# Grouped-query attention with rotary embedding and a gated low-rank residual

A Trainium2 kernel in raw Bass, and a series of changes to it. Each change is traced through the code, then its result is given.

The kernel normalises x, transposes it, projects q, k and v, applies the rotary step and runs attention over eight groups of four heads, with a tanh-gated dense and low-rank term beside it. PE fills the projection banks in the order of `PJ`, and `emptied(n)` gives the ACT or DVE count that frees the bank of entry n again. During the steps of `MIXED`, PE also issues the first group's row-maximum scores, which ACT and DVE reduce entry by entry. For each half, DVE multiplies by cosine and sine, Pool adds the two products, ACT casts the high part and Pool subtracts to get the low part. Counting semaphores such as `pj_full`, `rotated`, `part1` and `sm_full` order the engines.

## The inputs

The reference program's inputs, by name, type and shape:

~~~text
L0_attn_x: float32 [1, 1024, 512]
L0_attn_wq: float32 [512, 512]
L0_attn_bq: float32 [512]
L0_attn_wk: float32 [512, 128]
L0_attn_bk: float32 [128]
L0_attn_wv: float32 [512, 128]
L0_attn_bv: float32 [128]
L0_ffn_W: float32 [512, 512]
L0_ffn_b: float32 [512]
L0_ffn_A: float32 [8, 512, 16]
L0_ffn_B: float32 [8, 16, 512]
L0_ffn_p_scores: float32 [8]
~~~

## The kernel

This version passes the check below. Parts that the changes do not touch are left out, as marked.

~~~python
from contextlib import ExitStack
import numpy as np
import concourse.bass as bass
from concourse import mybir
from concourse.alu_op_type import AluOpType as ALU
F32 = mybir.dt.float32
BF16 = mybir.dt.bfloat16
F32R = mybir.dt.float32r
ACT = mybir.ActivationFunctionType
AX = mybir.AxisListType
P = 128
S = 1024
E = 512
H, KV = 32, 8
D = E // H
REP = H // KV
NT = S // P
NE = E // P
HALF = S // 2
TH = NT // 2
CHUNKS = H // KV
RANK = 128
PARTS, PART_BUFS, FIRST = 2, 3, 3
Q_SLOTS = (0, 0, 1)
K_SLOTS = (0, 1, 0)
ROWS = 64
KR = D * len(Q_SLOTS)
KM = KR + 2
SLOT_DMAS = 2 * len(Q_SLOTS)
VC = 32
PB = 4
ROW_ORDER = [j // 2 + (D // 2) * (j % 2) for j in range(D)]
PARTNER = [i ^ 4 for i in range(32)]
C_CLAMP, EPS_LN, EPS_M = 0.5, 1e-5, 1e-6
PJ = ([("xT", t, "act") for t in range(4)]
      + [("k", 0, "dve"), ("xT", 4, "act"), ("xT", 5, "act"), ("q", (0, 0), "dve"), ("xT", 6, "act"), ("xT", 7, "act"),
         ("k", 1, "dve"), ("q", (0, 1), "dve")]
      + [("rows of q", h, "act") for h in range(REP)]
      + [("v", 0, "dve"), ("rows of k", 1, "act"), ("rows of d", 0, "act")])
MIXED = [("q", (1, 0), 4), ("v", 1, 0), ("q", (1, 1), 4), ("u", 0, 3), ("q", (2, 0), 3), ("u", 1, 3), ("q", (2, 1), 3),
         ("z", 0, 3), ("q", (3, 0), 2), ("z", 1, 2), ("q", (3, 1), 2), ("z", 2, 3)]
WT_HIGH = {("u", 0, 0): 2, ("u", 0, 1): 3, ("q", (2, 0), 0): 0, ("q", (2, 0), 1): 1}
B_HIGH = ("u", 0, 2)
WT_LOW = {("u", 0, 2): 2, ("u", 1, 1): 3}
for _kind, _i, _rows in MIXED:
    if _kind == "z":
        PJ += [("m", _i, "act")] + ([("m", _i + 1, "act")] if _i == 2 else [])
    PJ += [(_kind, _i, "act" if (_kind, _i) == ("u", 1) else "dve")]
    if (_kind, _i) == ("z", 0):
        PJ += [("max0", 0, "act")]
PJ_AT = {(kind, i): n for n, (kind, i, _) in enumerate(PJ)}
def emptied(n):
    who = PJ[n][2]
    return who, sum(w == who for _, _, w in PJ[:n + 1])
ST_PER, SM_PER = 66, 66
MAX1_AT, MAX0_AT = 9, 41
OUT1_AT, OUT0_AT = 18, 50
LOWEST = -3.0e38
BURST, LAG = 3, 2
BURSTS = -(-REP * NT // BURST)
BLOCKS = 2 + 3 * (NT - 2) // 2
CUTS = ((0, 0, 384), (0, 384, HALF), (1, 0, 256), (1, 256, HALF))
assert BLOCKS == BURSTS
def st_score(g, s, h):
    i = 4 * s + h
    return ST_PER * g + i + (i >= MAX1_AT) + (i >= MAX0_AT)
def st_max1(g):
    return ST_PER * g + MAX1_AT
def st_max0(g):
    return ST_PER * g + MAX0_AT + 1
def block_parts(b):
    if b in (0, BLOCKS - 1):
        return [(0 if b == 0 else NT - 1, 0, HALF)]
    two, third = (b - 1) // 3, (b - 1) % 3
    return [(1 + 2 * two + kt, a, z) for kt, a, z in ((CUTS[0],), CUTS[1:3], CUTS[3:])[third]]
def blocks_through(g, s):
    kt = s % NT
    return 2 * BLOCKS * g + BLOCKS * (s // NT) + (1 + (3 * kt + 1) // 2 if kt < NT - 1 else BLOCKS)
def sm_base(g):
    return 64 + SM_PER * g
def sm_score(g, j):
    return sm_base(g) + j + (1 if j >= OUT1_AT else 0) + (1 if j >= OUT0_AT else 0)
def sm_out1(g):
    return sm_base(g) + OUT1_AT
def sm_out0(g):
    return sm_base(g) + OUT0_AT + 1
LAST = KV - 1
PAIRED = (0, 2, 1, 3)
LAST_RING, LAST_MAX1 = 4, 8
BANK_C, BANK_Z, BANK_M = 2, (3, 0), 1
LAST_BANK_M = (4, "out1", 5, 6, "out0", 7, "tail")
SPLITS = {4: ((0, 1), (2,)), 5: ((3, 4), ()), 6: ((5, 6), (7, 8, 9))}
PIECE_U, PIECE_B = 2 * NE, 2 * NE + 1
PART_PAIRS = ((0, 0), (0, 1), (1, 0))
LATE_UNITS = {0: [(4, 0), (4, 1), (4, 2)], 1: [(4, 3), (4, NE), (5, 0)], 2: [(5, 1), (5, 2), (5, 3)],
              3: [(5, NE), (6, 0), (6, 1)], 4: [(6, 2), (6, 3), (6, NE)], 5: [(7, 0), (7, 1), (7, 2)],
              6: [(7, 3), (7, NE)]}
def last_score(s, k):
    i = 4 * s + k
    return i + (i >= LAST_MAX1)
def last_values(s):
    return 2 * BLOCKS * LAST + (s // 2 + 1 if s < 2 * NT - 2 else s - NT + 2)
def build(nc, x, wq, wk, wv, biases, bv, wT, b, A, B, p_sc, cosT, sinT, ident, identb, ones, out):
    ctx = ExitStack()
    with ctx:
        def sb(name, shape, dt=F32):
            return ctx.enter_context(nc.sbuf_tensor(name, shape, dt))
        def sem(name):
            return ctx.enter_context(nc.semaphore(name))
        with nc.sbuf_tensor("x_high_parts", [P, 2 * NE * HALF], F32R) as x_high_parts:
# ... lines 111 to 114 left out
        with nc.sbuf_tensor("in_front_of_wq", [P, wq_at], F32):
            with nc.sbuf_tensor("wq_high", [P, NE, E], F32R) as wq_high:
# ... lines 117 to 119 left out
        def piece(start, *shape):
            letters = "abcd"[:len(shape)]
            return arena[:, start:start + int(np.prod(shape))].rearrange(
                f"p ({' '.join(letters)}) -> p {' '.join(letters)}", **dict(zip(letters, shape)))
# ... lines 124 to 131 left out
        with nc.sbuf_tensor("x_low_parts", [P, 2 * NE * HALF], F32R) as x_low_parts:
# ... lines 133 to 136 left out
        with nc.sbuf_tensor("wT_low_parts", [P, NE, E], F32R) as wT_low_parts:
            pass
        wT_sb = sb("wT_sb", [P, NE, E])
        with nc.sbuf_tensor("a_u_parts", [P, 2, E], F32R) as a_u_parts:
# ... lines 141 to 143 left out
        with nc.sbuf_tensor("wk_sb", [P, NE, P], F32) as wk_sb:
            pass
        with nc.sbuf_tensor("k_first", [P, HALF], F32R) as k_first:
            pass
        heads0 = sb("heads0", [P, HALF])
        with nc.sbuf_tensor("wT_high3", [P, E], F32R) as wT_high3:
# ... lines 150 to 153 left out
        with nc.sbuf_tensor("a_low_parts", [P, NE, RANK], F32R) as a_low:
            pass
        A_sb = sb("A_sb", [P, NE, RANK])
        with nc.sbuf_tensor("b_low_parts", [RANK, E], F32R) as b_low:
            pass
        B_sb = sb("B_sb", [RANK, E])
        with nc.sbuf_tensor("u_high_parts", [RANK, HALF], F32R) as u_high_part:
# ... lines 161 to 164 left out
        with nc.sbuf_tensor("in_front_of_wT", [P, TH - 1, E], F32):
            with nc.sbuf_tensor("wT_high2", [P, E], F32R) as wT_high2:
# ... lines 167 to 170 left out
        def part(n, which):
            if n < FIRST:
                return qA[:, n // 2, 2, 2 * (n % 2) + which, :]
            return parts[:, n % PART_BUFS, which, :].bitcast(F32R)
        with nc.sbuf_tensor("put_col", [P, 2 * (1 + REP) * P], F32R) as put_cols:
            put_col = put_cols[:, :].rearrange("p (k h m) -> p k h m", k=PARTS, m=P)
        with nc.sbuf_tensor("relus", [P, 2, HALF], F32) as relus:
            with nc.sbuf_tensor("wq_low", [P, 2, NE, P], F32R) as wq_low:
# ... lines 179 to 181 left out
        with nc.sbuf_tensor("in_front_of_B", [P, 2, E], F32):
            with nc.sbuf_tensor("b_high_parts", [RANK, E], F32R) as b_high:
                pass
        m_sb = sb("m_sb", [P, 3, E])
        def rotated_at(n):
            return m_sb[:, 0, :] if n == 0 else rot[:, n % 2, :]
        difference = m_sb[:, 1, :]
        def difference_part(which):
            return qA[:, FIRST // 2, 2, 2 * (FIRST % 2) + which, :]
# ... lines 191 to 196 left out
        def wT_high(c):
            if c < 2:
                return wq_high[:, :, c * P:(c + 1) * P]
            return (wT_high2, wT_high3)[c - 2][:, :].rearrange("p (c n) -> p c n", c=NE)
        def by_columns(a):
            return a.rearrange("p (c n) -> p c n", c=NE)
# ... lines 203 to 224 left out
        sm = ctx.enter_context(nc.psum_tensor("sm", [P, 4, HALF], F32))
        st = ctx.enter_context(nc.psum_tensor("st", [P, 3, HALF], F32))
        oT = ctx.enter_context(nc.psum_tensor("oT", [P, HALF], F32))
        def last_bank(n):
            return sm[:, BANK_C, :] if n % LAST_RING == 3 else st[:, n % LAST_RING, :]
        def pj(n):
            return oT[:, :] if n % 4 == 3 else st[:, n % 4, :]
# ... lines 232 to 271 left out
        def late_part(n, which):
            place, slot = 1 + n // 5, 2 * (n % 5) + which
            if slot < 2 * REP:
                return qA[:, slot // REP, place, slot % REP, :]
            return kA[:, place, (slot - 2 * REP) * HALF:(slot - 2 * REP + 1) * HALF]
        def late_piece(n):
            if n < 2 * NE:
                return wT_sb[:, n - NE, :]
            return uT[:, HALF:S] if n == PIECE_U else B_sb[:, :]
        def dense(t):
            return z_sb[:, t, :] if t < TH else late_gate[:, t - TH, :]
        LATE = (KV - 1) * REP * D
# ... lines 284 to 308 left out
            def maxima_row(g, half):
                base = ROWS * (g % 2)
                sp.dma_start(qA[base + KR:base + KM, half, g // 2, :, :].bitcast(F32)
                             .rearrange("p h (r c) -> p (h r) c", c=P),
                             maxT[:, half, :].bitcast(F32)).then_inc(max_in, 16)
            def low_maxima(half):
                for part in range(2):
                    sp.dma_start(qA[KR + part:KR + part + 1, half, 0, 2:4, :].bitcast(F32)
                                 .rearrange("p h (r c) -> p (h r) c", c=P),
                                 maxT[16 * part + 8:16 * part + 16, half, :].bitcast(F32)).then_inc(low_max, 16)
# ... lines 319 to 327 left out
            def first_rows(n, half):
                for slot in sorted(range(len(Q_SLOTS)), key=lambda k: Q_SLOTS[k]):
                    sp.wait_ge((part1, part2)[Q_SLOTS[slot]], n + 1)
                    sp.dma_start(q_first[slot * D:(slot + 1) * D, half, :, :].bitcast(F32),
                                 part(n, Q_SLOTS[slot])[0:ROWS, :].bitcast(F32)).then_inc(first_put[half], 16)
# ... lines 333 to 400 left out
        def _(pool):
            for n, v in enumerate((-0.5, 0.5, -1.0, 0.0)):
                pool.memset(consts[:, n:n + 1], v).then_inc(const_set, 1)
            pool.memset(vg[:, :, :, D + 1:VC], 0.0).then_inc(const_set, 1)
            pool.memset(vg[:, :, :, D:D + 1], 2.0).then_inc(const_set, 1)
            pool.memset(kA[:, :, :].bitcast(F32), -1.0).then_inc(ones_set, 1)
            pool.wait_ge(const_set, 6)
            def put_columns(k):
                to = wq_rows if k < 2 else wq_high_rows
                for odd in range(2):
                    pool.tensor_copy(to[:, k, odd], wq_came[:, k, odd]).then_inc(wq_put, 1)
            def low_columns(k):
                for odd in range(2):
                    pool.tensor_tensor(wq_low_rows[:, k - 2, odd], wq_came[:, k, odd],
                                       wq_high_rows[:, k, odd].bitcast(F32), ALU.subtract).then_inc(wq_low_done, 1)
            for t in range(NT):
                pool.wait_ge(mean_var, t + 1)
                pool.tensor_scalar(mv[:, t, 1:2], mv[:, t, 1:2], EPS_LN, None, ALU.add).then_inc(eps_added, 1)
                pool.wait_ge(eps_added, t + 1)
                pool.tensor_tensor(rstd[:, t:t + 1], mv[:, t, 1:2], consts[:, 0:1], ALU.pow).then_inc(rstd_done, 1)
                if t == TH:
                    pool.wait_ge(wq0_in, 16)
# ... lines 423 to 437 left out
            def rope_sum(n):
                pool.wait_ge(sin_mul, n + 1)
                pool.tensor_tensor(rotated_at(n), rotated_at(n), swp[:, n % 2, :], ALU.add).then_inc(rotated, 1)
            def low_part(n):
                pool.wait_ge(part1, n + 1)
                pool.tensor_tensor(part(n, 1), rotated_at(n), part(n, 0).bitcast(F32),
                                   ALU.subtract).then_inc(part2, 1)
            def low_of_tokens(hh):
                pool.wait_ge(x_high_done, hh + 1)
                for c in range(NE):
                    pool.tensor_tensor(x_low[:, hh, c, :], xT[:, hh, c, :], x_high[:, hh, c, :].bitcast(F32),
                                       ALU.subtract).then_inc((x_low0_done, x_low1_done)[hh], 1)
            def maxima(half, count, filled, emptied_by):
                if count <= 2:
                    pool.wait_ge(sm_free, filled)
                else:
                    pool.wait_ge(max_both, filled)
                if emptied_by is not None:
                    pool.wait_ge(*emptied_by)
                pool.tensor_tensor(maxp[:, half, 0:16], row_top[:, half, :], consts[:, 3:4].broadcast_to((P, 16)),
                                   ALU.add).then_inc(max_hi, 1)
                pool.wait_ge(max_hi, count)
                pool.tensor_tensor(maxp[:, half, 16:32], row_top[:, half, :], maxp[:, half, 0:16],
                                   ALU.subtract).then_inc(max_parts, 1)
            rope_sum(0)
            for n in range(len(halves) - 2):
                low_part(n)
                if (halves[n]) == ("k", 1):
                    pool.tensor_tensor(difference, rotated_at(0), rotated_at(n), ALU.subtract).then_inc(diff_done, 1)
                if halves[n] == ("q", (0, 1)):
                    pool.wait_ge(pj_full, PJ_AT["rows of d", 0] + 1)
                    pool.wait_ge(wq_put, 2 * CHUNKS)
                    low_columns(2)
                    low_columns(3)
                    pool.wait_ge(a_high_done, 1)
                    pool.tensor_tensor(a_low[:, :, :], A_sb[:, :, :], a_high.bitcast(F32),
                                       ALU.subtract).then_inc(a_low_done, 1)
                    pool.wait_ge(pj_full, PJ_AT["q", (1, 0)] + 1)
                    low_of_tokens(0)
                if halves[n] == ("q", (1, 0)):
                    pool.wait_ge(pj_full, PJ_AT["q", (1, 1)] + 1)
                    low_of_tokens(1)
                if halves[n] == ("q", (1, 1)):
                    for k, c in enumerate((0, 1)):
                        pool.wait_ge(wT_high_done, 3 + k)
                        pool.tensor_tensor(by_columns(wT_low_parts[:, c, :]), by_columns(wT_sb[:, c, :]),
                                           wT_high(c).bitcast(F32), ALU.subtract).then_inc(wT_low_pool, 1)
                    pool.wait_ge(b_high_done, 1)
                    pool.tensor_tensor(b_low[:, :], B_sb[:, :], b_high[:, :].bitcast(F32),
                                       ALU.subtract).then_inc(b_low_done, 1)
                if halves[n] == ("q", (2, 0)):
                    maxima(0, 1, 32, None)
                if n < len(halves) - 3:
                    rope_sum(n + 1)
                if (halves[n]) == ("k", 1):
                    pool.wait_ge(diff_hi, 1)
                    pool.tensor_tensor(difference_part(1), difference, difference_part(0).bitcast(F32),
                                       ALU.subtract).then_inc(diff_lo, 1)
            def split(n):
                rope_sum(n)
                low_part(n)
            def gamma(t):
                pool.wait_ge(norm_done, 2 * t + (3 if t == 2 else 2))
                pool.tensor_tensor(gam[:, t, :], norms[:, t, :], consts[:, 1:2].broadcast_to((P, 2)),
                                   ALU.pow).then_inc(pow_step, 1)
                pool.wait_ge(pow_step, 4 * t + 1)
                pool.tensor_scalar(gam[:, t, 1:2], gam[:, t, 1:2], EPS_M, None, ALU.add).then_inc(pow_step, 1)
                pool.wait_ge(pow_step, 4 * t + 2)
                pool.tensor_tensor(gam[:, t, 1:2], gam[:, t, 1:2], consts[:, 2:3], ALU.pow).then_inc(pow_step, 1)
                pool.wait_ge(pow_step, 4 * t + 3)
                pool.tensor_tensor(gam[:, t, 0:1], gam[:, t, 0:1], gam[:, t, 1:2], ALU.mult).then_inc(pow_step, 1)
                pool.wait_ge(pow_step, 4 * t + 4)
                pool.tensor_scalar(gam[:, t, 0:1], gam[:, t, 0:1], C_CLAMP, 1.0, ALU.mult,
                                   ALU.min).then_inc(gamma_done, 1)
            def group_values(g):
                cols = slice(g * D, (g + 1) * D)
                if g >= 2:
                    pool.wait_ge(pv_done, 2 * BLOCKS * (g - 1))
                pool.tensor_tensor(vg[:, g % 2, :, 0:D], v_sb[:, :, cols],
                                   bv_sb[:, cols].unsqueeze(1).broadcast_to((P, NT, D)), ALU.add).then_inc(v_ready, 1)
            gamma(0)
            split(len(halves) - 2)
            gamma(1)
            split(len(halves) - 1)
            pool.wait_ge(pj_dve, emptied(PJ_AT["v", 1])[1])
            pool.wait_ge(bv_in, 16)
            group_values(0)
            maxima(1, 2, 64, None)
            def first_sum(t):
                pool.wait_ge(gamma_done, t + 1)
                pool.wait_ge(pj_act, emptied(PJ_AT["m", t])[1])
                pool.tensor_scalar(m_sb[:, t % 3, :], m_sb[:, t % 3, :], gam[:, t, 0:1], None,
                                   ALU.mult).then_inc(m_scaled, 1)
                pool.wait_ge(m_scaled, {2: 1, 3: 3}[t])
                pool.tensor_tensor(z_sb[:, t, :], z_sb[:, t, :], m_sb[:, t % 3, :], ALU.add).then_inc(gate_in, 1)
            def first_gate(t):
                pool.wait_ge(gate_tanh, t + 1)
                pool.tensor_scalar(m_sb[:, t % 3, :], m_sb[:, t % 3, :], 1.0, None, ALU.add).then_inc(m_scaled, 1)
                pool.wait_ge(m_scaled, {1: 2, 2: 4, 3: 5}[t])
                pool.tensor_tensor(z_sb[:, t, :], z_sb[:, t, :], m_sb[:, t % 3, :], ALU.mult).then_inc(gate_done, 1)
# ... lines 538 to 543 left out
            def scale_turned(n, to):
# ... lines 545 to 550 left out
                pool.tensor_tensor(to.rearrange("p t (h d) -> p t h d", h=REP), came[:, :, :, 0:D],
                                   sums.unsqueeze(3).broadcast_to((P, TH, REP, D)), ALU.mult).then_inc(heads_scaled, 1)
            def finish(g, half, n, gate_at):
                pool.wait_ge(heads_scaled, 2 * g + half + 1)
# ... lines 555 to 559 left out
                pool.tensor_tensor(x_sb[:, ts, cols], x_sb[:, ts, cols], gated[:, :, :],
                                   ALU.add).then_inc(group_done, 1)
            def split_late(n):
                if n < NE:
                    pool.tensor_copy(late_part(n, 0), x_high[:, 1, n, :]).then_inc(late_high, 1)
                    pool.tensor_copy(late_part(n, 1), x_low[:, 1, n, :]).then_inc(late_low, 1)
                    return
                if n == NE:
# ... lines 568 to 570 left out
                pool.tensor_tensor(late_part(n, 1), late_piece(n), late_part(n, 0).bitcast(F32),
                                   ALU.subtract).then_inc(late_low, 1)
            def step(g, first=False):
                early, later = SPLITS.get(g, ((), ()))
# ... lines 575 to 615 left out
        def _(act):
# ... lines 617 to 629 left out
            def cast(n):
                act.wait_ge(rotated, n + 1)
                if n == FIRST + PART_BUFS:
                    act.wait_ge(first_put[1], 48)
                if n >= FIRST + PART_BUFS:
                    act.wait_ge(stacked[n - PART_BUFS], 16 * SLOT_DMAS)
                act.activation(part(n, 0), rotated_at(n), ACT.Copy).then_inc(part1, 1)
            def put_k(what, i):
                e = PJ_AT[what, i]
                act.wait_ge(pj_full, e + 1)
                rows = slice(i * ROWS, i * ROWS + KR)
                act.activation(k_first[rows, :], pj(e)[rows, :], ACT.Copy).then_inc(pj_act, 1)
            def put_q():
                for h in range(REP):
                    e = PJ_AT["rows of q", h]
                    act.wait_ge(pj_full, e + 1)
                    act.activation(qA[0:ROWS + KR, 0, 0, h, :], pj(e)[0:ROWS + KR, :], ACT.Copy).then_inc(pj_act, 1)
            def keep_u(hh):
                e = PJ_AT["u", hh]
                act.wait_ge(a_in, 32)
                act.wait_ge(pj_full, e + 1)
                act.activation(u_high_part[:, :] if hh == 0 else uT[:, HALF:S], pj(e), ACT.Copy,
                               scale=p_sb[:, 0:1]).then_inc(u_high_done if hh == 0 else pj_act, 1)
            def first_relu(e):
                act.wait_ge(sm_full, 2 * e + 1)
                if e >= 2:
                    act.wait_ge(sm_free, 2 * (e - 1))
                act.activation(relus[:, e % 2, :], sm[:, 2 * e % 4, :], ACT.Relu).then_inc(relu_done, 1)
            def gate_tanh_of(t):
                act.wait_ge(gate_in, t + 1)
                act.activation(m_sb[:, t % 3, :], dense(t), ACT.Tanh, scale=0.5).then_inc(gate_tanh, 1)
            def square_of_m(t, norms_in):
                n = PJ_AT["m", t]
                act.wait_ge(pj_full, n + 1)
                if t == 2:
                    act.wait_ge(pj_full, PJ_AT["m", TH - 1] + 1)
                if t >= 3:
                    act.wait_ge(gate_done, t - 2)
                if t >= 1:
                    act.wait_ge(norm_done, norms_in)
                act.activation(junk[:, 1, :], pj(n), ACT.Square,
                               accum_out=norms[:, t, 1:2]).then_inc(norm_done, 1)
                act.activation(m_sb[:, t % 3, :], pj(n), ACT.Copy).then_inc(pj_act, 1)
# ... lines 673 to 680 left out
            def squares(t):
                square_of_m(t, 2 * t)
                square_of_z(t)
# ... lines 684 to 691 left out
            def high_of_wT(c):
                act.wait_ge(ffn_in, 48)
                act.wait_ge(wq_low_done, 4)
                act.wait_ge(pj_full, PJ_AT["q", (1, 1)] + 1)
                act.activation(wT_high(c), by_columns(wT_sb[:, c, :]), ACT.Copy).then_inc(wT_high_done, 1)
            entry, waiting = 0, None
            for kind, i, rows in MIXED:
                if kind == "v":
                    cast(waiting)
                    waiting = None
                if (kind, i) == ("z", 2):
                    square_of_m(2, 4)
                    square_of_m(3, 5)
                for r in range(rows):
                    if r == 2 and waiting is not None:
                        cast(waiting)
                        waiting = None
                    if (kind, i, r) in WT_HIGH:
                        high_of_wT(WT_HIGH[kind, i, r])
                    if (kind, i, r) == B_HIGH:
                        act.activation(b_high[:, :], B_sb[:, :], ACT.Copy).then_inc(b_high_done, 1)
                    first_relu(entry)
                    entry += 1
                    if (kind, i, r) == ("q", (1, 0), 1):
                        act.wait_ge(a_in, 32)
                        act.wait_ge(pj_full, PJ_AT["xT", NT - 1] + 1)
                        act.activation(a_high, A_sb[:, :, :], ACT.Copy).then_inc(a_high_done, 1)
                    if (kind, i, r) == ("z", 1, 1):
                        gate_tanh_of(0)
                if kind == "q":
                    waiting = halves.index((kind, i))
                elif waiting is not None:
                    cast(waiting)
                    waiting = None
                if kind == "u":
                    keep_u(i)
                if kind == "z" and i != 2:
                    squares(i)
                if (kind, i) == ("z", 0):
                    act.wait_ge(pj_full, PJ_AT["max0", 0] + 1)
                    act.activation(maxT[:, 0, :], pj(PJ_AT["max0", 0]).bitcast(BF16)[0:32, 0:P],
                                   ACT.Copy).then_inc(pj_act, 1)
            def evacuate(blocks, half, free):
                act.wait_ge(pv_done, blocks)
                if free is not None:
                    act.wait_ge(*free)
                act.activation(heads[half], oT[:, :], ACT.Copy).then_inc(heads_out, 1)
            def copy_turned(n, at):
                act.wait_ge(sm_full, at + 1)
                act.wait_ge(heads_scaled, n)
                act.activation(turned, sm[:, at % 4, :], ACT.Copy).then_inc(turned_out, 1)
            def step(g, first=False):
                for s in range(16):
                    for h in range(REP):
# ... lines 746 to 764 left out
                        if first and h == 0 and s == 0:
                            act.wait_ge(sin_mul, len(halves))
                        if first and h == 0 and s == 1:
                            act.wait_ge(part2, len(halves))
                        if first and h == 0 and s == 2:
                            act.wait_ge(dense3_full, 1)
                        if first and h == 0 and s == 3:
                            act.wait_ge(stacked[len(halves) - 1], 16 * SLOT_DMAS)
                        act.activation(probs[:, s % PB, h, :], st[:, st_score(0, s, h) % 3, :], ACT.Exp,
                                       scale=float(D) ** -0.5).then_inc(st_free, 1)
# ... lines 775 to 807 left out
        def _(dve):
            def normalise(t):
                dve.wait_ge(rstd_done, t + 1)
                if t >= 2:
                    dve.wait_ge(pj_full, PJ_AT["xT", t - 2] + 1)
                dve.tensor_scalar(xn[:, t % 2, :], x_sb[:, t, :], mv[:, t, 0:1], rstd[:, t:t + 1],
                                  ALU.subtract, ALU.mult).then_inc(xn_done, 1)
            dve.memset(zeros, 0.0).then_inc(zeros_set, 1)
            for t in range(NT):
# ... lines 817 to 823 left out
            def rope(kind, i):
                n = halves.index((kind, i))
                col = CHUNKS if kind == "k" else i[0]
                hh = i if kind == "k" else i[1]
                e = PJ_AT[kind, i]
                tok = slice(hh * HALF, (hh + 1) * HALF)
                dve.wait_ge(pj_full, e + 1)
                if n >= 2:
                    dve.wait_ge(part2, n - 1)
                if n == 4:
                    dve.wait_ge(diff_done, 1)
                dve.scalar_tensor_tensor(rotated_at(n), pj(e), bias[:, col, 0:1], cos_sb[:, tok],
                                         ALU.add, ALU.mult).then_inc(cos_mul, 1)
                dve.stream_shuffle(swp[:, n % 2, :], pj(e), PARTNER).then_inc(pj_dve, 1)
                dve.wait_ge(pj_dve, emptied(e)[1])
                dve.scalar_tensor_tensor(swp[:, n % 2, :], swp[:, n % 2, :], bias[:, col, 1:2], sin_sb[:, tok],
                                         ALU.add, ALU.mult).then_inc(sin_mul, 1)
            dve.wait_ge(small_in, 64)
            dve.wait_ge(tab_in, 64)
            for kind, i in halves[:4]:
                rope(kind, i)
            def keep_values(hh):
                e = PJ_AT["v", hh]
                dve.wait_ge(pj_full, e + 1)
                dve.tensor_copy(v_sb[:, hh * TH:(hh + 1) * TH, :],
                                pj(e).rearrange("p (t n) -> p t n", t=TH)).then_inc(pj_dve, 1)
            keep_values(0)
            def top_of_sum(to, bank, n):
                dve.wait_ge(relu_done, n + 1)
                return dve.tensor_tensor_reduce(relus[:, n % 2, :], bank, relus[:, n % 2, :], 1.0, LOWEST,
                                                ALU.add, ALU.max, to)
            def first_row_max(e):
                dve.wait_ge(sm_full, 2 * e + 2)
                top_of_sum(row_top[:, e // 16, e % 16:e % 16 + 1], sm[:, (2 * e + 1) % 4, :], e).then_inc(sm_free, 2)
            def row_max(g, j, count):
                n, e = sm_score(g, j), j // 2
                dve.wait_ge(sm_full, n + 1)
                dve.tensor_reduce(half_top[:, e // 16, e % 16, j % 2:j % 2 + 1], sm[:, n % 4, :], AX.X,
                                  ALU.max).then_inc(sm_free, count)
            def both_halves(g, half):
                dve.wait_ge(sm_free, sm_score(g, 32 * half + 31) + 1)
                dve.wait_ge(max_parts, 2 * g + half + 1)
                dve.tensor_tensor(row_top[:, half, :], half_top[:, half, :, 0], half_top[:, half, :, 1],
                                  ALU.max).then_inc(max_both, 1)
            def gate_sum(t):
                dve.wait_ge(gamma_done, t + 1)
                if t < TH:
                    dve.wait_ge(pj_act, emptied(PJ_AT["m", t])[1])
                dve.scalar_tensor_tensor(dense(t), m_sb[:, t % 3, :], gam[:, t, 0:1], dense(t),
                                         ALU.mult, ALU.add).then_inc(gate_in, 1)
            def gate(t):
                dve.wait_ge(gate_tanh, t + 1)
                dve.scalar_tensor_tensor(dense(t), m_sb[:, t % 3, :], 1.0, dense(t),
                                         ALU.add, ALU.mult).then_inc(gate_done, 1)
            gate_work = {("z", 1, 0): (gate_sum, 0), ("q", (3, 1), 0): (gate, 0), ("z", 2, 0): (gate_sum, 1)}
            def low_of_wT(k, c):
                dve.wait_ge(wT_high_done, k + 1)
                dve.tensor_tensor(by_columns(wT_low_parts[:, c, :]), by_columns(wT_sb[:, c, :]),
                                  wT_high(c).bitcast(F32), ALU.subtract).then_inc(wT_low_dve, 1)
            def low_of_u():
                dve.wait_ge(u_high_done, 1)
                dve.scalar_tensor_tensor(u_low, pj(PJ_AT["u", 0]), p_sb[:, 0:1], u_high_part[:, :].bitcast(F32),
                                         ALU.mult, ALU.subtract).then_inc(pj_dve, 1)
            def add_b(t):
                e = PJ_AT["z", t]
                dve.wait_ge(pj_full, e + 1)
                dve.tensor_tensor(z_sb[:, t, :], pj(e), b_sb[:, :], ALU.add).then_inc(pj_dve, 1)
            n = 0
            for kind, i, rows in MIXED:
                if (kind, i) == ("z", 0):
                    dve.wait_ge(ffn_in, 48)
                for r in range(rows):
                    if (kind, i, r) == ("z", 2, 2):
                        add_b(2)
                    first_row_max(n)
                    n += 1
                    if (kind, i, r) in WT_LOW:
                        low_of_wT(WT_LOW[kind, i, r] - 2, WT_LOW[kind, i, r])
                    if (kind, i, r) in gate_work:
                        stage, t = gate_work[kind, i, r]
                        stage(t)
                if kind == "q":
                    rope("q", i)
                if (kind, i) == ("u", 0):
                    low_of_u()
                if kind == "v":
                    keep_values(i)
                if kind == "z" and i != 2:
                    add_b(i)
            def scale_heads(what, n, to, done):
                use = LAST_BANK_M.index(what)
                bank = sm[:, BANK_M, :].rearrange("p (t h c) -> p t h c", t=TH, h=REP)
                dve.wait_ge(m_full, use + 1)
                dve.wait_ge(heads_scaled, n)
                if done is not None:
                    dve.wait_ge(group_done, done)
                dve.reciprocal(rsum[:, :].rearrange("p (t h) -> p t h", t=TH), bank[:, :, :, D]).then_inc(sums_inv, 1)
                dve.wait_ge(sums_inv, n + 1)
                dve.tensor_tensor(to.rearrange("p t (h d) -> p t h d", h=REP), bank[:, :, :, 0:D],
                                  rsum[:, :].rearrange("p (t h) -> p t h", t=TH).unsqueeze(3)
                                  .broadcast_to((P, TH, REP, D)), ALU.mult).then_inc(heads_scaled, 1)
                dve.wait_ge(heads_scaled, n + 1)
                dve.sem_inc(m_free, 1)
            def group(g, first=False):
                for j in range(64):
# ... lines 929 to 933 left out
                    if first and j == 5:
                        dve.wait_ge(dense3_full, 1)
                        dve.tensor_tensor(z_sb[:, TH - 1, :], oT[:, :], b_sb[:, :], ALU.add).then_inc(dense3_free, 1)
            group(0, first=True)
            for g in range(1, LAST):
                group(g)
            both_halves(LAST - 1, 1)
            def late_dense(t):
                unread = uT[:, 0:HALF]
                use = LAST_BANK_M.index(t)
                dve.wait_ge(z_full, t - TH + 1)
                dve.tensor_tensor(dense(t), sm[:, BANK_Z[t % 2], :], b_sb[:, :], ALU.add).then_inc(z_free, 1)
                dve.wait_ge(gate_done, t - 2)
                dve.wait_ge(m_full, use + 1)
# ... lines 948 to 973 left out
            dve.tensor_tensor(x_sb[:, TH:NT, LATE:E], x_sb[:, TH:NT, LATE:E], scaled[:, :, :],
                              ALU.add).then_inc(group_done, 1)
        @block.tensor
        def _(pe):
            def claim(n):
                if n >= 4:
                    who, count = emptied(n - 4)
                    pe.wait_ge(pj_act if who == "act" else pj_dve, count)
            def project(kind, i, weight, columns, moving, rows=0):
                n = PJ_AT[kind, i]
# ... lines 984 to 991 left out
            def project_parts(kind, i, stationary, moving, rows):
                n = PJ_AT[kind, i]
                claim(n)
                for c in range(NE):
                    for of_s, of_m in PART_PAIRS:
                        mm = pe.matmul(pj(n), stationary(of_s, c), moving(of_m, c),
                                       start=(c == 0 and (of_s, of_m) == PART_PAIRS[0]),
                                       stop=(c == NE - 1 and (of_s, of_m) == PART_PAIRS[-1]))
                    if c == NE - 1:
                        mm.then_inc(pj_full, 1)
                    if c % 2 == 1:
                        for _ in range(max(0, min(2, rows - (c - 1)))):
                            next_maximum()
            def tokens(hh):
                return lambda which, c: (x_high, x_low)[which][:, hh, c, :]
            def tile_tokens(t):
                at = slice(t % TH * P, (t % TH + 1) * P)
                return lambda which, c: (x_high, x_low)[which][:, t // TH, c, at]
            def wT_part(which, c):
                return wT_high(c) if which == 0 else wT_low_parts[:, c, :]
            def low_rank(t):
                n = PJ_AT["m", t]
                claim(n)
                pe.wait_ge(pj_dve, emptied(PJ_AT["u", 0])[1])
                pe.wait_ge(b_low_done, 1)
                for of_u, of_b in PART_PAIRS:
                    mm = pe.matmul(pj(n), (u_high_part[:, t * P:(t + 1) * P], u_low[:, t * P:(t + 1) * P])[of_u],
                                   (b_high, b_low)[of_b][:, :],
                                   start=((of_u, of_b) == PART_PAIRS[0]), stop=((of_u, of_b) == PART_PAIRS[-1]))
                mm.then_inc(pj_full, 1)
# ... lines 1022 to 1028 left out
            def keep_warm(count):
                for _ in range(count):
                    pe.matmul(sm[:, 0, :], zeros[:, 0:P], zeros[:, :], start=True, stop=True)
# ... lines 1032 to 1089 left out
            pe.wait_ge(wq_put, 2 * CHUNKS)
            def score_rows(g, j, n, count):
                e, kh = j // 2, j % 2
                half, h, qt = e // 16, (e % 16) // TH, e % TH
                rows = slice(ROWS * (g % 2), ROWS * (g % 2) + KR)
                if n >= 4:
                    pe.wait_ge(sm_free, n - 3)
                pe.matmul(sm[:, n % 4, :], qA[rows, half, g // 2, h, qt * P:(qt + 1) * P],
                          kA[rows, g // 2, kh * HALF:(kh + 1) * HALF], start=True, stop=True).then_inc(sm_full, count)
            entries = iter(range(32))
            def next_maximum():
# ... lines 1101 to 1110 left out
                for kh in range(2):
                    n = 2 * e + kh
                    if n >= 4:
                        pe.wait_ge(sm_free, n - 3)
                    if kh == 0:
                        queries = qA[0:KR, half, 0, h, qt * P:(qt + 1) * P]
# ... lines 1117 to 1120 left out
            def turn_maxima(out_bank, half):
                return pe.transpose(out_bank.bitcast(BF16)[0:32, 0:P], maxp[:, half, :], idb_sb[:, :])
            for kind, i, rows in MIXED:
# ... lines 1124 to 1128 left out
                if (kind, i) == ("u", 0):
                    pe.wait_ge(x_high_done, 2)
                    pe.wait_ge(x_low0_done, NE)
                    pe.wait_ge(a_low_done, 1)
                if (kind, i) == ("u", 1):
                    pe.wait_ge(x_low1_done, NE)
                if (kind, i) == ("q", (2, 0)):
                    pe.wait_ge(wq_low_done, 4)
                if (kind, i) == ("z", 0):
                    pe.wait_ge(wT_low_dve, 2)
                    pe.wait_ge(wT_low_pool, 2)
                if kind == "q" and i[0] > 1:
                    k, hh = i
                    project_parts("q", i, lambda which, c: wq_high[:, c, k * P:(k + 1) * P] if which == 0
                                  else wq_low[:, k - 2, c, :], tokens(hh), rows)
                if kind == "u":
                    project_parts("u", i, lambda which, c: (a_high, a_low)[which][:, c, :], tokens(i), rows)
                if kind == "z":
                    low_rank(i)
                    if i == 2:
                        low_rank(TH - 1)
                    project_parts("z", i, tile_tokens(i), wT_part, rows)
                if (kind, i) == ("z", 0):
                    pe.wait_ge(idb_in, 16)
                    n = PJ_AT["max0", 0]
                    claim(n)
                    pe.wait_ge(max_parts, 1)
                    turn_maxima(pj(n), 0).then_inc(pj_full, 1)
            pe.wait_ge(const_set, 6)
            def dense3(part):
                if part == 0:
                    claim_bank(3)
                for c in (2 * part, 2 * part + 1):
                    for of_x, of_w in PART_PAIRS:
                        mm = pe.matmul(oT[:, :], tile_tokens(TH - 1)(of_x, c), wT_part(of_w, c),
# ... lines 1164 to 1167 left out
            def claim_bank(bank):
                claim(4 + max(n for n in range(len(PJ)) if n % 4 == bank))
# ... lines 1170 to 1188 left out
            def turn_heads(half, bank, n_heads):
                pe.wait_ge(heads_out, n_heads)
                for t in range(TH):
                    mm = pe.transpose(bank[:, t * P:(t + 1) * P], heads[half][:, t * P:(t + 1) * P], id_sb[:, :])
                return mm
            def group(g, first=False):
                rows = slice(ROWS * (g % 2), ROWS * (g % 2) + KM)
                for i in range(64):
                    s, h = i // REP, i % REP
                    half, kt, burst = s // NT, s % NT, i % (REP * NT) // BURST
                    if i == MAX1_AT:
                        pe.wait_ge(max_parts, 2 * g + 2)
                        pe.wait_ge(st_free, st_max1(g) - 2)
                        turn_maxima(st[:, st_max1(0) % 3, :], 1).then_inc(st_full, 1)
                    if i == MAX0_AT:
                        pe.wait_ge(max_parts, 2 * g + 3)
                        pe.wait_ge(st_free, st_max0(g) - 2)
                        turn_maxima(st[:, st_max0(0) % 3, :], 0).then_inc(st_full, 1)
# ... lines 1207 to 1271 left out
            def last_turn(what, half, n_heads):
                claim_m(what)
                turn_heads(half, sm[:, BANK_M, :], n_heads).then_inc(m_full, 1)
# ... lines 1275 to 1326 left out
def kernel(L0_attn_x, L0_attn_wq, L0_attn_bq, L0_attn_wk, L0_attn_bk, L0_attn_wv, L0_attn_bv,
# ... lines 1328 to 1330 left out
    def rows(a):
        a = np.asarray(a)
        a = a.reshape(*a.shape[:-1], -1, KV, D)[..., ROW_ORDER]
        return np.moveaxis(a, -1, -2).reshape(*a.shape[:-3], -1)
    def columns(a):
        own = a.reshape(-1, D, KV)
        partner = own.reshape(-1, D // 2, 2, KV)[:, :, ::-1].reshape(own.shape)
        return np.stack([own, partner], -1).reshape(-1, P, 2)
# ... lines 1339 to 1364 left out
    args = {k: nc.dram_tensor(f"in_{k}", v.shape, mybir.dt.from_np(v.dtype), kind="ExternalInput").ap()
            for k, v in ((k, arrays[f"in_{k}"]) for k in f)}
    out = nc.dram_tensor("out", (S, E), F32, kind="ExternalOutput").ap()
# ... lines 1368 to 1371 left out
~~~

## The check

Each version is built for the chip and then run in the instruction-level simulator with its race detector on. The run must end, and the outputs must be finite and agree with the reference within bounds. A version can fail by a data race (a PSUM bank conflict among them), a semaphore race, a deadlock, NaN or inf, wrong values, a read of memory that it has not written, or a refusal by the build. The simulator fills memory that was never written with NaN and refuses most reads of bytes that still belong to an earlier tile.

## Change 1, to the kernel above

~~~diff
--- before.py
+++ after.py
@@ -38,9 +38,10 @@
       + [("rows of q", h, "act") for h in range(REP)]
       + [("v", 0, "dve"), ("rows of k", 1, "act"), ("rows of d", 0, "act")])
 MIXED = [("q", (1, 0), 4), ("v", 1, 0), ("q", (1, 1), 4), ("u", 0, 3), ("q", (2, 0), 3), ("u", 1, 3), ("q", (2, 1), 3),
-         ("z", 0, 3), ("q", (3, 0), 2), ("z", 1, 2), ("q", (3, 1), 2), ("z", 2, 3)]
+         ("z", 0, 3), ("q", (3, 0), 2), ("q", (3, 1), 2), ("z", 1, 2), ("z", 2, 3)]
 WT_HIGH = {("u", 0, 0): 2, ("u", 0, 1): 3, ("q", (2, 0), 0): 0, ("q", (2, 0), 1): 1}
 B_HIGH = ("u", 0, 2)
+CAST_LATER = (("u", 0), ("z", 2))
 WT_LOW = {("u", 0, 2): 2, ("u", 1, 1): 3}
 for _kind, _i, _rows in MIXED:
     if _kind == "z":
@@ -517,8 +518,8 @@
                                    bv_sb[:, cols].unsqueeze(1).broadcast_to((P, NT, D)), ALU.add).then_inc(v_ready, 1)
             gamma(0)
             split(len(halves) - 2)
+            split(len(halves) - 1)
             gamma(1)
-            split(len(halves) - 1)
             pool.wait_ge(pj_dve, emptied(PJ_AT["v", 1])[1])
             pool.wait_ge(bv_in, 16)
             group_values(0)
@@ -703,7 +704,7 @@
                     square_of_m(2, 4)
                     square_of_m(3, 5)
                 for r in range(rows):
-                    if r == 2 and waiting is not None:
+                    if r == 2 and waiting is not None and (kind, i) not in CAST_LATER:
                         cast(waiting)
                         waiting = None
                     if (kind, i, r) in WT_HIGH:
@@ -716,11 +717,13 @@
                         act.wait_ge(a_in, 32)
                         act.wait_ge(pj_full, PJ_AT["xT", NT - 1] + 1)
                         act.activation(a_high, A_sb[:, :, :], ACT.Copy).then_inc(a_high_done, 1)
-                    if (kind, i, r) == ("z", 1, 1):
+                    if (kind, i, r) == ("q", (3, 1), 1):
                         gate_tanh_of(0)
                 if kind == "q":
+                    if waiting is not None:
+                        cast(waiting)
                     waiting = halves.index((kind, i))
-                elif waiting is not None:
+                elif waiting is not None and (kind, i) != CAST_LATER[0]:
                     cast(waiting)
                     waiting = None
                 if kind == "u":
@@ -875,7 +878,7 @@
                 dve.wait_ge(gate_tanh, t + 1)
                 dve.scalar_tensor_tensor(dense(t), m_sb[:, t % 3, :], 1.0, dense(t),
                                          ALU.add, ALU.mult).then_inc(gate_done, 1)
-            gate_work = {("z", 1, 0): (gate_sum, 0), ("q", (3, 1), 0): (gate, 0), ("z", 2, 0): (gate_sum, 1)}
+            gate_work = {("q", (3, 1), 0): (gate_sum, 0), ("z", 1, 0): (gate, 0)}
             def low_of_wT(k, c):
                 dve.wait_ge(wT_high_done, k + 1)
                 dve.tensor_tensor(by_columns(wT_low_parts[:, c, :]), by_columns(wT_sb[:, c, :]),
@@ -893,8 +896,6 @@
                 if (kind, i) == ("z", 0):
                     dve.wait_ge(ffn_in, 48)
                 for r in range(rows):
-                    if (kind, i, r) == ("z", 2, 2):
-                        add_b(2)
                     first_row_max(n)
                     n += 1
                     if (kind, i, r) in WT_LOW:
@@ -908,8 +909,9 @@
                     low_of_u()
                 if kind == "v":
                     keep_values(i)
-                if kind == "z" and i != 2:
+                if kind == "z":
                     add_b(i)
+            gate_sum(1)
             def scale_heads(what, n, to, done):
                 use = LAST_BANK_M.index(what)
                 bank = sm[:, BANK_M, :].rearrange("p (t h c) -> p t h c", t=TH, h=REP)
~~~

The change moves `("q", (3, 1))` ahead of `("z", 1)` in `MIXED` and shifts the casts, the final `split`, `gate_tanh_of(0)`, `add_b(2)` and the gate work to match. Two things are to be checked: whether ACT and DVE empty banks in the new `PJ` order that `emptied` counts, and whether the waits among `cast`, `split`, `gate_sum`, `gate_tanh_of` and `gamma` form no cycle.

In the new `MIXED`, `PJ` entries 26 to 35 are m0, z0, max0, q(3,0), q(3,1), m1, z1, m2, m3, z2. DVE frees z0 with `add_b`, the two q halves with `rope`, then z1 and z2 with `add_b`: `pj_dve` 12 to 16. ACT copies m0, max0, m1, m2, m3: `pj_act` 16 to 20. The Trainium skill's page "PSUM — Partial Sum Buffer" calls both queues strict FIFO, so each `emptied` count names its own bank.

Pool runs `gamma(0)`, `split(8)`, `split(9)`, `gamma(1)`. `squares(0)` on ACT follows z0's rows and feeds `gamma(0)`. DVE's `gate_sum(0)` at row 0 of q(3,1) waits only for that gamma and m0's copy, and it releases `gate_tanh_of(0)` after row 1. `cast(8)` follows the rows; its `rotated` 9 comes from `split(8)` after DVE's rope of q(3,0). The rope of q(3,1) then lets `split(9)` raise `rotated` to 10 for `cast(9)` after z1's rows.

`gamma(1)` needs `squares(1)`, which follows `cast(9)`, and `gate_sum(1)` stands after DVE's `MIXED` loop. `cast(5)` moves to row 2 of q(2,0). What Pool holds behind its `low_part(5)` is first needed after that: `rotated` 7 by `cast(6)`, `part2` 6 by the rope of q(2,1), the low parts of wT and B by PE at z0. Every wait points at earlier work, so no cycle forms.

Verdict: it passes the check.

Result: the version passed the check.

## Change 2, to the kernel above

~~~diff
--- before.py
+++ after.py
@@ -469,14 +469,15 @@
                     pool.wait_ge(wq_put, 2 * CHUNKS)
                     low_columns(2)
                     low_columns(3)
+                if halves[n] == ("q", (1, 0)):
                     pool.wait_ge(a_high_done, 1)
                     pool.tensor_tensor(a_low[:, :, :], A_sb[:, :, :], a_high.bitcast(F32),
                                        ALU.subtract).then_inc(a_low_done, 1)
-                    pool.wait_ge(pj_full, PJ_AT["q", (1, 0)] + 1)
-                    low_of_tokens(0)
-                if halves[n] == ("q", (1, 0)):
+                    pool.wait_ge(x_high_done, 2)
                     pool.wait_ge(pj_full, PJ_AT["q", (1, 1)] + 1)
-                    low_of_tokens(1)
+                    for c in range(NE):
+                        pool.tensor_tensor(x_low[:, 1, c, :], xT[:, 1, c, :], x_high[:, 1, c, :].bitcast(F32),
+                                           ALU.subtract).then_inc(x_low1_done, 1)
                 if halves[n] == ("q", (1, 1)):
                     for k, c in enumerate((0, 1)):
                         pool.wait_ge(wT_high_done, 3 + k)
~~~

The change moves the `a_low` subtraction to the `("q", (1, 0))` step of the Pool loop and replaces both `low_of_tokens` calls there with one inline loop over `x_low[:, 1]`. Two things are to be checked: whether `a_low_done` is raised without needing work queued behind the PE's wait on it, and whether `x_low[:, 0]` is written and `x_low0_done` reaches `NE` before `("u", 0)`.

The `a_low` subtraction now follows `low_part(4)`, which needs `part1` 5. ACT's `cast(4)` supplies that at `("v", 1)`, and `a_high_done` comes from row 1 of `("q", (1, 0))`; both precede ACT's `("u", 0)`. `a_low_done` is therefore raised without PE passing its waits for that step.

`low_of_tokens(0)` made `NE` = 4 increments through `(x_low0_done, x_low1_done)[hh]`. The diff deletes that call, and the inline loop uses index 1 and raises `x_low1_done` only. `x_low[:, 0]` is left unwritten here, and PE stops at `pe.wait_ge(x_low0_done, NE)` with the count at 0.

Entries 0 to 7 of the maxima have been issued, 16 counts of `sm_full`. Entry 8 comes from `next_maximum()` inside `project_parts("u", ...)`, behind that wait. ACT's `first_relu(8)` waits for `sm_full` 17 and DVE's `first_row_max(8)` for 18. ACT would call `cast(5)` at row 2 of `("u", 0)`, so Pool's `low_part(5)` waits for `part1` 6. PE, ACT, DVE and Pool are all parked, and none can raise `x_low0_done`.

Verdict: it deadlocks.

Result: the version deadlocked.

~~~text
DeadlockException: Deadlock detected!
simulate(): machine quiescent with 17 timeline(s) still parked — deadlock:
  core 0 I-123: parked on SemWait { wait: SyncWait { sync_type: semaphore, id: 132, ant_name: Some("part1"), wait_mode: sem_ge_imm, wait_value: Some(6), wait_reg: None }, receive_overhead_ns: 0 }
  core 0 I-2365: parked on SemWait { wait: SyncWait { sync_type: semaphore, id: 173, ant_name: Some("sm_full"), wait_mode: sem_ge_imm, wait_value: Some(18), wait_reg: None }, receive_overhead_ns: 11 }
  core 0 I-368: parked on SemWait { wait: SyncWait { sync_type: semaphore, id: 132, ant_name: Some("part1"), wait_mode: sem_ge_imm, wait_value: Some(6), wait_reg: None }, receive_overhead_ns: 35 }
[cut]
~~~

## Change 3, to the kernel above

~~~diff
--- before.py
+++ after.py
@@ -875,7 +875,12 @@
                 dve.wait_ge(gate_tanh, t + 1)
                 dve.scalar_tensor_tensor(dense(t), m_sb[:, t % 3, :], 1.0, dense(t),
                                          ALU.add, ALU.mult).then_inc(gate_done, 1)
-            gate_work = {("z", 1, 0): (gate_sum, 0), ("q", (3, 1), 0): (gate, 0), ("z", 2, 0): (gate_sum, 1)}
+            gate_work = {("q", (3, 0), 1): (gate_sum, 0), ("z", 1, 0): (gate, 0)}
+            def low_of_tokens():
+                dve.wait_ge(x_high_done, 1)
+                for c in range(NE):
+                    dve.tensor_tensor(x_low[:, 0, c, :], xT[:, 0, c, :], x_high[:, 0, c, :].bitcast(F32),
+                                      ALU.subtract).then_inc(x_low0_done, 1)
             def low_of_wT(k, c):
                 dve.wait_ge(wT_high_done, k + 1)
                 dve.tensor_tensor(by_columns(wT_low_parts[:, c, :]), by_columns(wT_sb[:, c, :]),
@@ -904,6 +909,8 @@
                         stage(t)
                 if kind == "q":
                     rope("q", i)
+                if (kind, i) == ("q", (1, 0)):
+                    low_of_tokens()
                 if (kind, i) == ("u", 0):
                     low_of_u()
                 if kind == "v":
@@ -1148,7 +1155,7 @@
                     if i == 2:
                         low_rank(TH - 1)
                     project_parts("z", i, tile_tokens(i), wT_part, rows)
-                if (kind, i) == ("z", 0):
+                if (kind, i) == ("z", 1):
                     pe.wait_ge(idb_in, 16)
                     n = PJ_AT["max0", 0]
                     claim(n)
~~~

The change adds a DVE `low_of_tokens` for `x_low[:, 0]`, edits `gate_work`, dropping `(gate_sum, 1)`, and moves the PE's `max0` transpose from after `("z", 0)` to after `("z", 1)`. Two things are to be checked: whether `x_low[:, 0]` has one writer, so that `x_low0_done` at `NE` means all chunks are written, and whether the PE fills banks in `PJ` order, as `pj_full` counts assume.

Pool still calls `low_of_tokens(0)` in its `("q", (0, 1))` step and writes `x_low[:, 0, c, :]` for c = 0 to 3 once `pj_full` reaches 20. The DVE function writes the same four chunks after `rope("q", (1, 0))`, which waits for the same 20. Neither waits for the other. Together they raise `x_low0_done` eight times, so 4 can mean chunks 0 and 1 written twice.

`x_low_parts` is opened in an inner `with`, the form that lets two tensors hold one range, as `wT_low_parts` closes just before `wT_sb`. Pool's wait for the projection of q(1,0) before it writes `x_low[:, 0]` fits the same layout: `x_low` lies on the bytes of `xT`, and the subtraction is in place. Whichever engine comes second to a chunk reads `xT[:, 0, c, :]` where `x_low` now stands. The simulator refuses that read; carried out, it would subtract `x_high` twice.

The second place is also broken, later. `PJ` keeps max0 at 28, but PE fills q(3,0) next, so ACT's wait for `pj_full` 29 passes before the transpose. The `x_low` work belongs to `("u", 0)`, entry 22, so its fault is met first.

Verdict: it reads memory that it has not written, or goes out of bounds.

Result: the version read memory that it had not written, or went out of bounds.

~~~text
RuntimeError: Attempt to read data for sbuf tensor xT_sb (id: 12) accessed memory that's potentially conflicting with
  - x_low_parts (line 132, 
~~~

## Change 4, on top of change 1

~~~diff
--- before.py
+++ after.py
@@ -704,7 +704,7 @@
                     square_of_m(2, 4)
                     square_of_m(3, 5)
                 for r in range(rows):
-                    if r == 2 and waiting is not None and (kind, i) not in CAST_LATER:
+                    if r == 2 and waiting is not None:
                         cast(waiting)
                         waiting = None
                     if (kind, i, r) in WT_HIGH:
~~~

The change drops the `CAST_LATER` test from the row-2 cast, so ACT casts the waiting `("q", (1, 1))` half at row 2 of `("u", 0)`. Two things are to be checked: whether `rotated` reaches that half's count without needing work ACT issues after this `cast`, and whether every half is still cast exactly once and in order, so that `part1` counts name the right half.

Row 2 of `("u", 0)` now calls `cast(5)` before `first_relu(10)`, and it waits for `rotated` 6. Pool's `rope_sum(5)` raises that after `sin_mul` 6, DVE's rope of q(1,1), which follows row maxima 4 to 7. In front of it on Pool stand `low_part(4)`, fed by `cast(4)` at `("v", 1)`, the `a_low` work, fed from row 1 of `("q", (1, 0))`, and `low_of_tokens(1)`. That last one needs `x_high_done` 2 and `pj_full` 22; PE passed both before issuing entries 8 and 9, which ACT has already handled in rows 0 and 1. So `rotated` 6 needs nothing that ACT issues later. As 5 is below `FIRST + PART_BUFS` = 6, `stacked` is not waited for.

`waiting` becomes `None` there, so row 2 of `("q", (2, 0))` casts nothing. The casts in this loop are 4 at `("v", 1)`, 5 here, 6 and 7 at row 2 of `("u", 1)` and `("z", 0)`, 8 after q(3,1)'s rows and 9 after z1's. Each of these halves comes once, in rising order on one ACT queue, so `part1` n + 1 names half n.

Verdict: it passes the check.

Result: the version passed the check.
